# A change to a kernel

A Trainium2 kernel in raw Bass. Each change is traced through the code before it is run; then its result is given, and at the end why.

## The inputs

From the reference program:

~~~python
kernel_name = 'mk_seq_preln_d1_jaxref_r2_8c6c0f'
_drawn_inputs = setup_inputs
def setup_inputs(seed: int=0):
    np.random.seed(seed)
    _w = jnp.asarray
    def _L0_attn_setup():
        import math
        import jax, jax.numpy as jnp
        import numpy as np
        D_MODEL = 512
        NHEAD = 16
        DK = D_MODEL // NHEAD
        FACTOR = 5
        B, L = (4, 4096)
        U = max(1, min(FACTOR * math.ceil(math.log(L + 1)), L))
        key = jax.random.key(seed)
        ks = jax.random.split(key, 10)
        s = 1.0 / math.sqrt(D_MODEL)
        inp = {'x': jax.random.normal(ks[0], (B, L, D_MODEL), dtype=jnp.float32), 'Wq': jax.random.normal(ks[1], (D_MODEL, D_MODEL), dtype=jnp.float32) * s, 'bq': jnp.zeros((D_MODEL,), dtype=jnp.float32), 'Wk': jax.random.normal(ks[2], (D_MODEL, D_MODEL), dtype=jnp.float32) * s, 'bk': jnp.zeros((D_MODEL,), dtype=jnp.float32), 'Wv': jax.random.normal(ks[3], (D_MODEL, D_MODEL), dtype=jnp.float32) * s, 'bv': jnp.zeros((D_MODEL,), dtype=jnp.float32), 'Wo': jax.random.normal(ks[4], (D_MODEL, D_MODEL), dtype=jnp.float32) * s, 'bo': jnp.zeros((D_MODEL,), dtype=jnp.float32), 'idx_k': jax.random.permutation(ks[5], L)[:U].astype(jnp.int32)}
        return inp
    _L0_attn_in = _L0_attn_setup()
    def _L0_ffn_setup():
        import jax, jax.numpy as jnp
        import numpy as np
        B, N, D = (4, 1024, 512)
        SPARSITY = 0.01
        key = jax.random.key(seed)
        k1, k2, k3 = jax.random.split(key, 3)
        x = jax.random.normal(k1, (B, N, D), dtype=jnp.float32)
        spatial = jax.random.normal(k2, (D, D), dtype=jnp.float32) * 0.02
        freq = jnp.fft.fft(spatial, axis=-1)
        k = int(D * SPARSITY)
        mag = jnp.abs(freq)
        kth = jax.lax.top_k(mag, k)[0][:, -1:]
        w_sparse = jnp.where(mag >= kth, freq, 0.0 + 0j)
        bias = jax.random.normal(k3, (D,), dtype=jnp.float32) * 0.01
        return {'x': x, 'w_freq_real': jnp.real(w_sparse).astype(jnp.float32), 'w_freq_imag': jnp.imag(w_sparse).astype(jnp.float32), 'bias': bias}
    _L0_ffn_in = _L0_ffn_setup()
    _d = {'L0_attn_x': _L0_attn_in['x'], 'L0_attn_Wq': _L0_attn_in['Wq'], 'L0_attn_bq': _L0_attn_in['bq'], 'L0_attn_Wk': _L0_attn_in['Wk'], 'L0_attn_bk': _L0_attn_in['bk'], 'L0_attn_Wv': _L0_attn_in['Wv'], 'L0_attn_bv': _L0_attn_in['bv'], 'L0_attn_Wo': _L0_attn_in['Wo'], 'L0_attn_bo': _L0_attn_in['bo'], 'L0_attn_idx_k': _L0_attn_in['idx_k'], 'L0_ffn_w_freq_real': _L0_ffn_in['w_freq_real'], 'L0_ffn_w_freq_imag': _L0_ffn_in['w_freq_imag'], 'L0_ffn_bias': _L0_ffn_in['bias']}
    _x0 = _d['L0_attn_x']
    _d['L0_attn_x'] = jax.random.normal(jax.random.fold_in(jax.random.key(seed), 1), (16, 1024, 512), dtype=_x0.dtype)
    del _x0
    return _d
def setup_inputs(seed=0):
    import zlib
    import numpy as np
    out = dict(_drawn_inputs(seed))
    spreads = {'L0_attn_bq': (0.0, 0.8),
     'L0_attn_bk': (0.0, 0.8),
     'L0_attn_bv': (0.0, 0.1),
     'L0_attn_bo': (0.0, 0.1)}
    factors = {'L0_attn_Wq': 2.695, 'L0_ffn_bias': 8.0}
    for name, (base, spread) in spreads.items():
        noise = np.random.default_rng([zlib.crc32(name.encode()), seed]).standard_normal(out[name].shape)
        drawn = base * np.exp(spread * noise) if base else spread * noise
        out[name] = jnp.asarray(drawn.astype(out[name].dtype))
    for name, factor in factors.items():
        out[name] = (out[name] * factor).astype(out[name].dtype)
    return out
~~~

## The kernel

This version passes the check below. Parts that the changes do not touch are left out, as marked.

~~~python
from contextlib import ExitStack
import numpy as np
import concourse.bass as bass
from concourse import mybir
ALU = mybir.AluOpType
ACT = mybir.ActivationFunctionType
AX_X = mybir.AxisListType.X
AX_XY = mybir.AxisListType.XY
F32 = mybir.dt.float32
F32R = mybir.dt.float32r
F16 = mybir.dt.float16
U32 = mybir.dt.uint32
I32 = mybir.dt.int32
P = 128
EPS = 1e-5
HI, LO = 0, 1
MARK = 2048.0
C_IDENT, C_HEAD, C_QHALF, C_DMASK, C_HROW, C_IDX0 = 0, 128, 132, 136, 200, 208
C_END = 216
def shapes_of(x, idx_k):
    B, L, D = x.shape
    H = 16
    U = idx_k.shape[0] if len(idx_k.shape) == 1 else idx_k.shape[0] * idx_k.shape[1] // B
    return B, L, D, H, D // H, U
def constants(B, L, D, H, DK, U):
    HU = 2 * U
    BASE = (HU + 31) // 32 * 32
# ... lines 28 to 48 left out
    SR, NS = sample_tiles(B, U)
# ... lines 50 to 53 left out
def sample_tiles(B, U):
    SR = max(r for r in range(1, P + 1) if (B * U) % r == 0)
    return SR, B * U // SR
def sample_positions(idx_k, B):
    SR, NS = sample_tiles(B, idx_k.shape[0])
    return np.ascontiguousarray(np.tile(np.asarray(idx_k), B).reshape(NS, SR).T)
def column_tiles(bias):
    return np.ascontiguousarray(np.asarray(bias).reshape(-1, P).T)
def build(nc, x, wq, bq, wk, bk, wv, bv, wo, bo, wfr, wfi, fbias, c32, c16, trig, sbase, spos, out):
    B, L, D, H, DK, U = shapes_of(x, spos)
    LT = L // P
    CT = D // P
    NP_ = H // 2
    HU = 2 * U
    BASE = (HU + 31) // 32 * 32
    KR = BASE + 1
    SW = 4 * U + 4
    SR, NS = sample_tiles(B, U)
    FH = D // 2 + 1
    SCALE = float(DK) ** -0.5
    LAST = B - 1
    q_rows = nc.dram_tensor("q_rows", (L * H, DK), F32, kind="Internal").ap()
    q_by_row = q_rows.rearrange("(t p h) d -> p t (h d)", p=P, h=H)
    x_rows = x.rearrange("b l d -> (b l) d")
    k_samples = nc.dram_tensor("k_samples", (P, CT, B * U), F32, kind="Internal").ap()
    ctx = ExitStack()
    with ctx:
        def sb(name, shape, dt):
            return ctx.enter_context(nc.sbuf_tensor(name, shape, dt))
        def early(name, shape, dt):
            with nc.sbuf_tensor(name, shape, dt) as t:
                return t
        def sem(name):
            return ctx.enter_context(nc.semaphore(name))
        W = {n: sb(f"w_{n}", [P, 2, CT, D], F32R) for n in ("q", "k", "v", "o")}
# ... lines 89 to 95 left out
        TRI = 2 * CT * (FH + 1)
        tri = pre[:, 0:TRI].rearrange("p (t c n) -> p t c n", t=2, c=CT)
        K_AT = (TRI, TRI + D)
        pre_r = early("before_loop_r", [P, 4 * L], F32R)
        XS = TRI + 2 * D
# ... lines 101 to 146 left out
        dense = [ctx.enter_context(nc.psum_tensor(f"dense{k}", [P, 512], F32)) for k in range(2)]
        turn = [ctx.enter_context(nc.psum_tensor(f"turn{k}", [P, 512], F32)) for k in range(2)]
        score = ctx.enter_context(nc.psum_tensor("score", [P, 4, 512], F32))
# ... lines 150 to 178 left out
        eps_added = sem("eps_added")
# ... lines 180 to 248 left out
        SCATTER_AT = {4: 0, 5: 1, 7: 2}
        def dense_order():
            o = [("q", u) for u in range(8)] + [("v", t) for t in range(LT)] + [("k", 2), ("k", 3)]
            for p in range(NP_):
                if p < 4:
                    o.append(("k", 4 + p))
                if p >= 1:
                    o.append(("pv", p - 1))
                if p in SCATTER_AT:
                    o += [("sc", SCATTER_AT[p], h) for h in range(2)]
            o += [("pv", NP_ - 1), ("sc", 3, 0), ("sc", 3, 1)]
            o += [("o", t) for t in range(4, LT)] + [("f", t) for t in range(LT)]
            return o
        BETWEEN = [[] for _ in range(8)]
# ... lines 263 to 270 left out
        FIRST = [k for part in BETWEEN for k in part]
        FIRST_TURNS = [k for k in FIRST if k[0] != "km"]
        FT = len(FIRST_TURNS)
        assert NS % 2 == 0 and FT % 2 == 0 and FIRST_TURNS[-2:] == [("x", LT - 2), ("x", LT - 1)]
        TURNS = {last: {k: n for n, k in enumerate(turn_order(last))} for last in (False, True)}
        DENSES = {k: n for n, k in enumerate(dense_order())}
        TPI, DPI = len(TURNS[False]), len(DENSES)
# ... lines 278 to 298 left out
            def __init__(self, bank, free, full, full_at):
                self.bank, self.free, self.full, self.full_at = bank, free, full, full_at
        def turn_use(key, i, last):
            n = TURNS[last][key]
            names = list(TURNS[last])
            free = taken_of("t", names[n - 2], i) if n >= 2 else (xT_ready, i * LT + LT - 1 + n)
            return Use(turn[(FT + n) % 2], free, turn_full, i * TPI + FT + n + 1)
        def first_turn(*key):
            n = FIRST_TURNS.index(key)
            prev = FIRST_TURNS[n - 2] if n >= 2 else None
            free = taken_of("t", prev, -1 if prev[0] == "x" else 0) if prev else None
            return Use(turn[n % 2], free, turn_full, n + 1)
        def first_dense(k):
            return Use(dense[k % 2], taken_of("d", ("km", k - 2), 0) if k >= 2 else None, dense_full, k + 1)
        def dense_use(key, i):
            n = DENSES[key]
            free = taken_of("d", list(DENSES)[n - 2], i) if n >= 2 else (out_ready, i * LT + n + 1)
            return Use(dense[n % 2], free, dense_full, i * DPI + NS + n + 1)
        def spread(eng, p):
            return eng.tensor_tensor(qx[0:HU, p % 4, :].rearrange("r (x d) -> r x d", d=DK),
                                     qg[0:HU, p, :].unsqueeze(1).broadcast_to([HU, 4, DK]),
                                     cst[0:HU, C_QHALF:C_QHALF + 4].unsqueeze(2).broadcast_to([HU, 4, DK]), ALU.mult)
        def wait_keys(eng, n, i):
            if n < 2:
                eng.wait_ge(k_full, i * 2 + n + 1)
                return score[:, n, :]
            u = dense_use(("k", n), i)
            eng.wait_ge(dense_full, u.full_at)
            return u.bank[:, :]
        def wait_stage(eng, i, b, n):
            eng.wait_ge(stage_in[n % 4], 32 * i + 32 * b + 16 * (n // 4 + 1))
# ... lines 330 to 341 left out
            def weight(n, src):
                if n:
                    sp.wait_ge(weight_lo, n)
                sp.dma_start(prob[:, :, :].rearrange("p a (b n) -> p (a b) n", n=D),
                             src.rearrange("(c p) n -> p c n", p=P)).then_inc(weight_in, 16)
# ... lines 347 to 353 left out
            def first_tile(n):
                sp.wait_ge(norm_done[0], NS + n - 3 if n >= 4 else (NS - 1 - (NS - 1 - n) % 4) + 1)
                sp.dma_start(stage[:, n % 4, :], x[0, n * P:(n + 1) * P, :]).then_inc(stage_in[n % 4], 16)
            def keep(k):
                sp.wait_ge(kst_ready, k + 1)
                sp.dma_start(k_samples[:, :, k * SR:(k + 1) * SR], kst[:, :, k * SR:(k + 1) * SR]).then_inc(kst_stored, 16)
# ... lines 360 to 370 left out
                def next_tile(n):
                    if not last and n < LT:
                        sp.wait_ge(norm_done[0], i * LT + NS + LT + n - 3)
                        sp.dma_start(stage[:, n % 4, :], x[i + 1, n * P:(n + 1) * P, :]).then_inc(stage_in[n % 4], 16)
# ... lines 375 to 399 left out
        def standing(eng):
            eng.nop(nofuse=True)
        @block.gpsimd
        def _(pool):
# ... lines 404 to 407 left out
            def sample_rows(k):
                if k >= 4:
                    pool.wait_ge(norm_done[0], k - 3)
                    standing(pool)
                pool.indirect_dma_start(stage[0:SR, k % 4, :], None, x_rows[:, :],
                                        bass.IndirectOffsetOnAxis(ap=soffu[0:SR, k:k + 1], axis=0)).then_inc(sampled_in[k % 4], 16)
            def power(which, count, nth, n, rows):
                pool.wait_ge(mean_ready[which], count + 1)
                standing(pool)
                pool.tensor_scalar(vep[which][0:rows, n:n + 1], mv[which][0:rows, n, 1:2], EPS, 1.0,
                                   ALU.add, ALU.mult).then_inc(eps_added, 1)
                pool.wait_ge(eps_added, nth + 1)
                pool.tensor_tensor(rstd[which][0:rows, n:n + 1], vep[which][0:rows, n:n + 1],
                                   mhalf[0:rows, :], ALU.pow).then_inc(powered, 1)
                pool.wait_ge(powered, nth + 1)
                standing(pool)
                pool.tensor_scalar(nmr[which][0:rows, n:n + 1], mv[which][0:rows, n, 0:1], -1.0,
                                   rstd[which][0:rows, n:n + 1], ALU.mult, ALU.mult).then_inc(rstd_ready[which], 1)
# ... lines 426 to 437 left out
            PER = 2 * LT
            def batch(i, last):
                tiles = [0]
                def rstd1(n):
                    if not last and n < LT:
                        power(0, i * LT + NS + LT + n, i * PER + NS + LT + tiles[0], n, P)
                        tiles[0] += 1
                def rstd2(t):
                    power(1, i * LT + t, i * PER + NS + LT + tiles[0], t, P)
                    tiles[0] += 1
                def add_fb(t):
                    pool.wait_ge(norm_done[1], i * LT + t + 1)
                    pool.tensor_tensor(v_x1[:, t, :], v_x1[:, t, :], fb_b[:, :], ALU.add).then_inc(fb_added, 1)
# ... lines 451 to 460 left out
                def onehot(p):
                    if p >= 4 and p % 2 == 0:
                        pool.wait_ge(dense_full, dense_use(("sc", p // 2 - 2, 1), i).full_at)
                        standing(pool)
                    pool.tensor_scalar(oh[0:KR, p % 4, :], cst16[0:KR, 0:L], idxc[0:KR, p:p + 1], None,
                                       ALU.is_equal).then_inc(oh_ready, 1)
# ... lines 467 to 474 left out
                def add_bo(t):
                    pool.wait_ge(xres_in[t], i * 16 + 16)
                    pool.tensor_tensor(v_x1[:, t, :], v_x1[:, t, :], bo_b[:, :], ALU.add).then_inc(bo_added, 1)
# ... lines 478 to 488 left out
        def _(act):
            def wstage():
                return prob[:, :, :].rearrange("p a (b n) -> p (a b) n", n=D)
            def weight(n):
                act.wait_ge(weight_in, 16 * (n + 1))
                nc.scalar.activation(W["kqvo"[n]][:, HI], wstage(), ACT.Copy).then_inc(weight_hi, 1)
            def hi_of_turn(u, dst, done):
                act.wait_ge(turn_full, u.full_at)
                nc.scalar.activation(dst, u.bank[:, :].rearrange("p (c l) -> p c l", c=CT)[:, :, 0:dst.shape[-1]],
                                     ACT.Copy).then_inc(done, 1)
            def normal(which, count, n, src, dst, rows):
                act.wait_ge(rstd_ready[which], count + 1)
                nc.scalar.activation(dst, src, ACT.Identity, scale=rstd[which][0:rows, n:n + 1],
                                     bias=nmr[which][0:rows, n:n + 1]).then_inc(norm_done[which], 1)
            def xT_dst(n):
                return xT[:, HI, :, n * P:(n + 1) * P]
            def first_norm(m):
                s_, n = (True, m) if m < NS else (False, m - NS)
                if m >= 2:
                    key = ("s", m - 2) if m - 2 < NS else ("x", m - 2 - NS)
                    act.wait_ge(turn_full, first_turn(*key).full_at)
                rows = SR if s_ else P
                normal(0, m, n % LT, stage[0:rows, n % 4, :], xn1[0:rows, n % 2, :], rows)
# ... lines 512 to 558 left out
            def batch(i, last):
                T = lambda *k: turn_use(k, i, last)
                Dn = lambda *k: dense_use(k, i)
                def q_out(n):
                    d = Dn("q", n)
                    act.wait_ge(dense_full, d.full_at)
                    if n >= 2:
                        act.wait_ge(turn_full, T("q", n - 2).full_at)
                    nc.scalar.activation(q_e[:, n % 2, :], d.bank[:, :], ACT.Identity,
                                         bias=bq_c[:, n // 2:n // 2 + 1]).then_inc(qT_ready, 1)
                def qrow_out(n):
                    d = T("q", n)
                    act.wait_ge(turn_full, d.full_at)
                    if n >= 2:
                        act.wait_ge(q_stored[n % 2], i * 64 + 16 * (n // 2))
                    nc.scalar.activation(q_e[:, 2 + n % 2, :], d.bank[:, :], ACT.Copy).then_inc(qrow_ready, 1)
# ... lines 575 to 579 left out
                def v_out(t):
                    d = Dn("v", t)
                    act.wait_ge(dense_full, d.full_at)
                    if t == 0:
                        act.wait_ge(out_stored, i * 16 * LT + 16)
                    nc.scalar.activation(v_x1[:, t, :], d.bank[:, :], ACT.Copy).then_inc(v_ready, 1)
                for t in range(LT):
                    v_out(t)
                def k_out(n):
                    g, half = n // 2, n % 2
                    bank = wait_keys(act, n, i)
                    for e in range(2):
                        r_ = slice(64 * e, 64 * e + 64)
                        m = nc.scalar.activation(kp[r_, 2 * (g % 2) + e, half * 512:half * 512 + 512],
                                                 bank[r_, :], ACT.Identity, bias=bk_c[r_, g:g + 1])
                    m.then_inc(k_hi, 1)
                def qt_out(p):
                    u = T("qt", p)
                    act.wait_ge(turn_full, u.full_at)
                    if p >= 4:
                        act.wait_ge(s_full, i * NP_ + p - 3)
                    nc.scalar.activation(qtT[:, p % 4, HI, :], u.bank[:, 0:HU], ACT.Copy).then_inc(qtT_hi, 1)
                def exps(p):
                    act.wait_ge(negmax_ready, i * NP_ + p + 1)
                    if p >= 2:
                        act.wait_ge(turn_full, T("p", p - 2, 1).full_at)
                    nc.scalar.activation(prob[0:HU, p % 2, :], score[0:HU, 2 * (p % 2):2 * (p % 2) + 2, :], ACT.Exp,
                                         bias=negmax[0:HU, p % 2, 1:2], scale=SCALE,
                                         accum_out=psum_[0:HU, p % 2, 0:1]).then_inc(exp_done, 1)
                def pT_out(p):
                    for h in range(2):
                        u = T("p", p, h)
                        act.wait_ge(turn_full, u.full_at)
                        nc.scalar.activation(pT[:, p % 2, 4 * h:4 * h + 4, 0:HU],
                                             u.bank[:, :].rearrange("p (t r) -> p t r", t=4)[:, :, 0:HU],
                                             ACT.Copy).then_inc(pT_ready, 1)
                def sc_out(g):
                    for h in range(2):
                        d = Dn("sc", g, h)
                        act.wait_ge(dense_full, d.full_at)
                        nc.scalar.activation(xT[:, HI, g, h * 512:h * 512 + 512], d.bank[:, :],
                                             ACT.Copy).then_inc(ctx_hi, 1)
                def norm1(n):
                    if last or n >= LT:
                        return
                    if n >= 2:
                        act.wait_ge(turn_full, T("x", n - 2).full_at)
                    normal(0, i * LT + NS + LT + n, n, stage[:, n % 4, :], xn1[:, n % 2, :], P)
# ... lines 628 to 649 left out
                def x2_out(t):
                    hi_of_turn(T("x2", t), x2T[:, t % 2, HI, :, :], x2T_hi)
                def norm2(t):
                    if t >= LT:
                        return
                    if t >= 2:
                        act.wait_ge(turn_full, T("x2", t - 2).full_at)
                    normal(1, i * LT + t, t, v_x1[:, t, :], xn2[:, t % 2, :], P)
# ... lines 658 to 672 left out
        def _(pe):
            mm = nc.tensor.matmul
            def three_pass(dst, pairs, between=None):
                todo = [(l[a], r[b]) for l, r in pairs for a, b in ((HI, HI), (HI, LO), (LO, HI))]
                for n, (l, r) in enumerate(todo):
                    if between and n == len(todo) // 2:
                        between()
                    m = mm(dst, l, r, start=(n == 0), stop=(n == len(todo) - 1))
                return m
            def turn_tile(u, src, rows, ncol=CT):
                if u.free:
                    pe.wait_ge(*u.free)
                if rows < P:
                    standing(pe)
                for c in range(ncol):
                    m = nc.tensor.transpose(u.bank[:, c * P:c * P + rows], src[0:rows, c * P:(c + 1) * P],
                                            ident[0:rows, 0:rows])
                m.then_inc(turn_full, 1)
# ... lines 691 to 748 left out
            def batch(i, last):
                T = lambda *k: turn_use(k, i, last)
                Dn = lambda *k: dense_use(k, i)
                def q_proj(n):
                    g, half = n // 2, n % 2
                    d = Dn("q", n)
                    pe.wait_ge(*d.free)
                    if n < 2:
                        pe.wait_ge(xT_ready, i * LT + 4 * (half + 1))
                    three_pass(d.bank[:, :],
                               [([W["q"][:, a, c, g * P:(g + 1) * P] for a in (HI, LO)],
                                 [xT[:, a, c, half * 512:half * 512 + 512] for a in (HI, LO)])
                                for c in range(CT)]).then_inc(dense_full, 1)
# ... lines 762 to 782 left out
                def v_proj(t):
                    d = Dn("v", t)
                    pe.wait_ge(*d.free)
                    three_pass(d.bank[:, :],
                               [([xT[:, a, c, t * P:(t + 1) * P] for a in (HI, LO)],
                                 [W["v"][:, a, c, :] for a in (HI, LO)]) for c in range(CT)]).then_inc(dense_full, 1)
                def k_proj(n, between=None):
                    g, half = n // 2, n % 2
                    if n < 2:
                        pe.wait_ge(top_struck, i * 5 + 1)
                        bank, full = score[:, n, :], k_full
                    else:
                        pe.wait_ge(*Dn("k", n).free)
                        bank, full = Dn("k", n).bank[:, :], dense_full
                    three_pass(bank,
                               [([W["k"][:, a, c, g * P:(g + 1) * P] for a in (HI, LO)],
                                 [xT[:, a, c, half * 512:half * 512 + 512] for a in (HI, LO)])
                                for c in range(CT)], between).then_inc(full, 1)
# ... lines 801 to 816 left out
                def qt_turn(p):
                    u = T("qt", p)
                    pe.wait_ge(*u.free)
                    if p < 4:
                        pe.wait_ge(qx_ready, i * 4 + p + 1)
                    else:
                        pe.wait_ge(qx_pool, i * 4 + p - 3)
                    nc.tensor.transpose(u.bank[:, 0:HU], qx[0:HU, p % 4, :], ident[0:HU, 0:HU]).then_inc(turn_full, 1)
                def qk(p):
                    g = p // 2
                    pe.wait_ge(qtT_ready, i * NP_ + p + 1)
                    pe.wait_ge(k_ready, i * 8 + 2 * g + 2)
                    if p >= 2:
                        pe.wait_ge(exp_done, i * NP_ + p - 1)
                    for h in range(2):
                        for a in (HI, LO):
                            m = mm(score[0:HU, 2 * (p % 2) + h, :], qtT[:, p % 4, a, :],
                                   kp[:, p % 4, h * 512:h * 512 + 512], start=(a == HI), stop=(a == LO))
                    m.then_inc(s_full, 1)
                def p_turn(p):
                    pe.wait_ge(prob_ready, i * NP_ + p + 1)
                    for h in range(2):
                        u = T("p", p, h)
                        pe.wait_ge(*u.free)
                        for t in range(4):
                            m = nc.tensor.transpose(u.bank[:, t * P:t * P + HU],
                                                    prob[0:HU, p % 2, (4 * h + t) * P:(4 * h + t + 1) * P],
                                                    ident[0:HU, 0:HU])
                        m.then_inc(turn_full, 1)
                def pv(p):
                    d = Dn("pv", p)
                    pe.wait_ge(*d.free)
                    pe.wait_ge(pT_ready, i * 2 * NP_ + 2 * p + 2)
                    if p == 0:
                        pe.wait_ge(v_ready, i * LT + LT)
                    for t in range(LT):
                        m = mm(d.bank[0:KR, 0:2 * DK], pT[:, p % 2, t, 0:KR], v_x1[:, t, p * 2 * DK:(p + 1) * 2 * DK],
                               start=(t == 0), stop=(t == LT - 1))
                    m.then_inc(dense_full, 1)
                def scatter(g):
                    pe.wait_ge(delta_ready, i * NP_ + 2 * g + 2)
                    pe.wait_ge(oh_ready, i * NP_ + 2 * g + 2)
                    for h in range(2):
                        d = Dn("sc", g, h)
                        pe.wait_ge(*d.free)
                        for n, (e, a) in enumerate(((0, HI), (0, LO), (1, HI), (1, LO))):
                            m = mm(d.bank[:, :], delta[0:KR, g % 2, e, a, :], oh[0:KR, 2 * (g % 2) + e, h * 512:h * 512 + 512],
                                   start=(n == 0), stop=(n == 3))
                        m.then_inc(dense_full, 1)
                def o_part(t, groups):
                    if groups[0] == 0 and t % 2 == 0:
                        pe.wait_ge(exp_done, i * NP_ + NP_ - 1 + t // 2)
                    if t == 0:
                        pe.wait_ge(ctx_ready, i * 8 + {0: 4, 2: 6, 3: 7}[groups[0]])
                    todo = [(a, b, g) for g in groups for a, b in ((HI, HI), (HI, LO), (LO, HI))]
                    for n, (a, b, g) in enumerate(todo):
                        m = mm(score[:, t, :], xT[:, a, g, t * P:(t + 1) * P], W["o"][:, b, g, :],
                               start=(g == 0 and n == 0), stop=(g == CT - 1 and n == len(todo) - 1))
                    if groups[-1] == CT - 1:
                        m.then_inc(o_full, 1)
# ... lines 877 to 903 left out
                def o_proj(t):
                    d = Dn("o", t)
                    pe.wait_ge(*d.free)
                    if t == 4:
                        pe.wait_ge(ctx_ready, i * 8 + 8)
                    three_pass(d.bank[:, :],
                               [([xT[:, a, g, t * P:(t + 1) * P] for a in (HI, LO)],
                                 [W["o"][:, a, g, :] for a in (HI, LO)]) for g in range(CT)]).then_inc(dense_full, 1)
                def x2_turn(t):
                    pe.wait_ge(norm_done[1], i * LT + t + 1)
                    turn_tile(T("x2", t), xn2[:, t % 2, :], P)
                def x_turn(n):
                    pe.wait_ge(norm_done[0], i * LT + NS + LT + n + 1)
                    turn_tile(T("x", n), xn1[:, n % 2, :], P)
                def fourier(t):
                    d = Dn("f", t)
                    pe.wait_ge(*d.free)
                    if t == 0:
                        pe.wait_ge(g_lo, 4)
                    pe.wait_ge(x2T_ready, i * LT + t + 1)
                    three_pass(d.bank[:, :],
                               [([x2T[:, t % 2, a, c, :] for a in (HI, LO)],
                                 [W["g"][:, a, c, :] for a in (HI, LO)]) for c in range(CT)]).then_inc(dense_full, 1)
# ... lines 927 to 944 left out
        def _(dve):
            v = nc.vector
            counted = [0, 0]
            def stats(which, n, src, rows):
                v.bn_stats(bst[0:rows, which, n, :], src).then_inc(stats_done, 1)
                counted[1] += 1
                dve.wait_ge(stats_done, counted[0] + counted[1])
                standing(dve)
                v.bn_aggr(mv[which][0:rows, n, :], bst[0:rows, which, n, :]).then_inc(mean_ready[which], 1)
            def lo_of_turn(u, hi, lo, hi_sem, hi_at, done):
                dve.wait_ge(hi_sem, hi_at)
                v.tensor_tensor(lo, u.bank[:, :].rearrange("p (c l) -> p c l", c=CT)[:, :, 0:lo.shape[-1]],
                                hi.bitcast(F32), ALU.subtract).then_inc(done, 1)
            def xT_lo(u, n, at):
                cols_ = slice(n * P, (n + 1) * P)
                lo_of_turn(u, xT[:, HI, :, cols_], xT[:, LO, :, cols_], xT_hi, at, xT_ready)
# ... lines 961 to 974 left out
            def first_stats(m):
                if m < NS:
                    dve.wait_ge(sampled_in[m % 4], 16 * (m // 4 + 1))
                    stats(0, m, stage[0:SR, m % 4, :], SR)
                elif m < NS + LT:
                    n = m - NS
                    wait_stage(dve, 0, 0, n)
                    if n < NS:
                        dve.wait_ge(norm_done[0], n + 1)
                    stats(0, n, stage[:, n % 4, :], P)
            def weight(n):
                w = "kqvo"[n]
                dve.wait_ge(weight_hi, n + 1)
                v.tensor_tensor(W[w][:, LO], prob[:, :, :].rearrange("p a (b n) -> p (a b) n", n=D),
                                W[w][:, HI].bitcast(F32), ALU.subtract).then_inc(weight_lo, 1)
            up, down = slice(1, FH - 1), slice(D - 1, D // 2, -1)
            def g_join(j):
                if j < 4:
                    dve.wait_ge(g_copied, 2 * j + 1)
                    v.tensor_tensor(v_x1[:, j, 0:FH], score[:, 0, 0:FH], scr[:, 0:FH], ALU.add)
                    v.tensor_tensor(v_x1[:, j, down], score[:, 0, up], scr[:, up], ALU.subtract)
                    dve.wait_ge(g_copied, 2 * j + 2)
                    v.tensor_tensor(v_x1[:, 4 + j, 0:FH], score[:, 2, 0:FH], scr[:, 258:258 + FH], ALU.subtract)
                    v.scalar_tensor_tensor(v_x1[:, 4 + j, down], score[:, 2, up], -1.0, scr[:, 259:258 + FH - 1],
                                           ALU.mult, ALU.subtract).then_inc(g_joined, 1)
                else:
                    dve.wait_ge(g_copied, 8 + j - 3)
                    bank = 2 * (j % 2)
                    if j > 4:
                        dve.wait_ge(g_lo, j - 4)
                    v.scalar_tensor_tensor(scr[:, 0:FH], score[:, bank, 0:FH], 1.0 / D, scr[:, 516:516 + FH],
                                           ALU.mult, ALU.add)
                    v.scalar_tensor_tensor(scr[:, down], score[:, bank, up], 1.0 / D, scr[:, 517:516 + FH - 1],
                                           ALU.mult, ALU.subtract).then_inc(g_joined, 1)
                    dve.wait_ge(g_hi, j - 3)
                    v.tensor_tensor(W["g"][:, LO, j - 4, :], scr[:, 0:D], W["g"][:, HI, j - 4, :].bitcast(F32),
                                    ALU.subtract).then_inc(g_lo, 1)
            def first_work(key):
                kind, k = key
                if kind == "s":
                    xs = (xs0, xs1)[k % 2]
                    lo_of_turn(first_turn(*key), xs[:, HI], xs[:, LO], xs_hi, k + 1, xs_ready)
                    first_stats(k + 4)
                elif kind == "x":
                    xT_lo(first_turn(*key), k, k + 1)
                    first_stats(NS + k + 4)
            for j in range(8):
                g_join(j)
                if j == 0:
                    first_stats(0), first_stats(1), first_stats(2), first_stats(3)
                    dve.wait_ge(bias_in, 80)
                    for c in range(CT):
                        m = v.tensor_copy(xn2[:, 0, :][:, c * P:(c + 1) * P],
                                          bv_c[:, c:c + 1].broadcast_to([P, P]))
                    m.then_inc(bv_spread, 1)
                    dve.wait_ge(consts_in, 32)
                    v.tensor_copy(idxc[:, :], cst[:, C_IDX0:C_IDX0 + NP_]).then_inc(soff_step, 1)
                if j < 2:
                    weight(j)
                if j == 3:
                    weight(2)
                if j == 5:
                    weight(3)
                for key in BETWEEN[j]:
                    first_work(key)
            dve.wait_ge(bo_full, 1)
            v.tensor_tensor(bo_b[:, :], score[:, 0, :], bo_b[:, :], ALU.add).then_inc(bo_ready, 1)
            def batch(i, last):
                T = lambda *k: turn_use(k, i, last)
                Dn = lambda *k: dense_use(k, i)
                counted[:] = [i * 2 * LT + NS + LT, 0]
                dve.wait_ge(ks_in, i * 16 + 16)
                for h in range(4):
                    v.tensor_scalar(kbd[:, :, h * U:(h + 1) * U], ks[:, :, 0:U], cst[:, C_HEAD + h:C_HEAD + h + 1],
                                    SCALE, ALU.mult, ALU.mult).then_inc(kbd_step, 1)
                dve.wait_ge(kbd_step, i * 5 + 4)
                v.tensor_reduce(ksum[:, :, :], kbd[:, :, 0:4 * U].rearrange("p g (h u) -> p g h u", h=4), AX_X,
                                ALU.add).then_inc(kbd_step, 1)
                dve.wait_ge(kbd_step, i * 5 + 5)
                v.tensor_scalar(kbd[:, :, 4 * U:SW], ksum[:, :, :], 1.0 / U, None, ALU.mult).then_inc(kbd_ready, 1)
                def bn1(n):
                    if last or n >= LT:
                        return
                    wait_stage(dve, i, 1, n)
                    stats(0, n, stage[:, n % 4, :], P)
                for n in range(8):
                    g, half = n // 2, n % 2
                    for b in range(2):
                        use = 2 * n + b
                        t0 = half * 4 + 2 * b
                        s = score[:, use % 4, 0:2 * SW].rearrange("p (t k) -> p t k", t=2)
                        dve.wait_ge(m_full, i * 16 + use + 1)
                        mslot = mval[:, t0:t0 + 2, 4 * g:4 * g + 4]
                        v.tensor_reduce(mslot, s[:, :, 0:4 * U].rearrange("p t (h u) -> p t h u", h=4), AX_X,
                                        ALU.max).then_inc(m_max, 1)
                        dve.wait_ge(m_max, i * 16 + use + 1)
                        v.tensor_tensor(mslot, mslot, s[:, :, 4 * U:SW], ALU.subtract).then_inc(m_free, 1)
                    if 2 <= n < 6:
                        bn1(n - 2)
                dve.wait_ge(mT_full, i + 1)
                for r in range(6):
                    r8 = slice(8 * r, 8 * r + 8)
                    src = score[0:H, 0:2, :].rearrange("h a l -> h (a l)") if r == 0 else mT[:, :]
                    if r:
                        dve.wait_ge(top_struck, i * 5 + r)
                    standing(dve)
                    v.max(top_v[:, r8], src).then_inc(top_max, 1)
                    dve.wait_ge(top_max, i * 6 + r + 1)
                    standing(dve)
                    v.max_index(top_i[:, r8], top_v[:, r8], src).then_inc(top_found, 1)
                    if r < 5:
                        v.match_replace(mT[:, :], top_v[:, r8], src, -3.0e38).then_inc(top_struck, 1)
                dve.wait_ge(top_found, i * 6 + 6)
                v.tensor_copy(top_f[:, :], top_i[:, :]).then_inc(top_float, 1)
                dve.wait_ge(top_float, i + 1)
                v.tensor_tensor(rsel[:, :, :], top_f[:, 0:U].unsqueeze(1).broadcast_to([H, H, U]),
                                cst16[0:H, L:L + H * U].rearrange("h (a u) -> h a u", a=H), ALU.mult
                                ).then_inc(rsel_ready, 1)
                def k_lo(n):
                    bank = score[:, n, :] if n < 2 else Dn("k", n).bank
                    g, half = n // 2, n % 2
                    cols_ = slice(half * 512, half * 512 + 512)
                    dve.wait_ge(k_hi, i * 8 + n + 1)
                    for e in range(2):
                        r_, to = slice(64 * e, 64 * e + 64), slice(64 - 64 * e, 128 - 64 * e)
                        slot = 2 * (g % 2) + e
                        m = v.scalar_tensor_tensor(kp[to, slot, cols_], bank[r_, :], bk_c[r_, g:g + 1],
                                                   kp[r_, slot, cols_].bitcast(F32), ALU.add, ALU.subtract)
                    m.then_inc(k_ready, 1)
                dve.wait_ge(idx_full, i + 1)
                cols = score[0:HU, 2, 0:2 * NP_].rearrange("r (p two) -> r p two", two=2)[:, :, 0]
                v.tensor_copy(idxc[0:HU, :], cols).then_inc(idxc_ready, 1)
                v.scalar_tensor_tensor(qidx[0:HU, :], cols, float(H), cst[0:HU, C_HROW:C_HROW + NP_], ALU.mult,
                                       ALU.add).then_inc(qidx_ready, 1)
                def spread_q(p):
                    dve.wait_ge(q_gathered[p], i * 16 + 16)
                    spread(v, p).then_inc(qx_ready, 1)
                def row_max(p):
                    dve.wait_ge(s_full, i * NP_ + p + 1)
                    v.tensor_reduce(negmax[0:HU, p % 2, 0:1], score[0:HU, 2 * (p % 2):2 * (p % 2) + 2, :],
                                    AX_XY, ALU.max).then_inc(s_max, 1)
                    dve.wait_ge(s_max, i * NP_ + p + 1)
                    v.tensor_scalar(negmax[0:HU, p % 2, 1:2], negmax[0:HU, p % 2, 0:1], -SCALE, None,
                                    ALU.mult).then_inc(negmax_ready, 1)
                def weights(p):
                    dve.wait_ge(exp_done, i * NP_ + p + 1)
                    v.reciprocal(psum_[0:HU, p % 2, 1:2], psum_[0:HU, p % 2, 0:1]).then_inc(recip_done, 1)
                    dve.wait_ge(recip_done, i * NP_ + p + 1)
                    v.tensor_scalar(prob[0:HU, p % 2, :], prob[0:HU, p % 2, :], psum_[0:HU, p % 2, 1:2], -1.0 / L,
                                    ALU.mult, ALU.add).then_inc(prob_ready, 1)
                def delta_of(p):
                    g, e = p // 2, p % 2
                    d = Dn("pv", p)
                    cols_ = slice(e * 2 * DK, (e + 1) * 2 * DK)
                    dve.wait_ge(dense_full, d.full_at)
                    v.tensor_tensor(dtmp[0:KR, e, :], d.bank[0:KR, 0:2 * DK], cst[0:KR, C_DMASK:C_DMASK + 2 * DK],
                                    ALU.mult).then_inc(dtmp_ready, 1)
                    dve.wait_ge(dtmp_ready, i * NP_ + p + 1)
                    v.tensor_copy(delta[0:KR, g % 2, e, HI, cols_], dtmp[0:KR, e, :]).then_inc(delta_hi, 1)
                    dve.wait_ge(delta_hi, i * NP_ + p + 1)
                    v.tensor_tensor(delta[0:KR, g % 2, e, LO, cols_], dtmp[0:KR, e, :],
                                    delta[0:KR, g % 2, e, HI, cols_].bitcast(F32), ALU.subtract).then_inc(delta_ready, 1)
                def ctx_lo(g):
                    for h in range(2):
                        d = Dn("sc", g, h)
                        cols_ = slice(h * 512, h * 512 + 512)
                        dve.wait_ge(ctx_hi, i * 8 + 2 * g + h + 1)
                        v.tensor_tensor(xT[:, LO, g, cols_], d.bank[:, :], xT[:, HI, g, cols_].bitcast(F32),
                                        ALU.subtract).then_inc(ctx_ready, 1)
                def qt_lo(p):
                    u = T("qt", p)
                    dve.wait_ge(qtT_hi, i * NP_ + p + 1)
                    v.tensor_tensor(qtT[:, p % 4, LO, :], u.bank[:, 0:HU], qtT[:, p % 4, HI, :].bitcast(F32),
                                    ALU.subtract).then_inc(qtT_ready, 1)
                k_lo(0), k_lo(1)
                spread_q(0), spread_q(1)
                qt_lo(0)
                k_lo(2)
                qt_lo(1), spread_q(2), spread_q(3)
                row_max(0), qt_lo(2), k_lo(3), qt_lo(3), weights(0), row_max(1)
                for p in range(1, NP_):
                    if p + 1 < NP_:
                        row_max(p + 1)
                    if p == 1:
                        k_lo(4)
                    if p + 3 < NP_:
                        qt_lo(p + 3)
                    weights(p)
                    if p >= 4:
                        delta_of(p - 1)
                    elif p >= 2:
                        delta_of(p - 2)
                    if p < 4:
                        k_lo(4 + p)
                    if p == 3:
                        delta_of(2)
                    if p in SCATTER_AT:
                        ctx_lo(SCATTER_AT[p])
                delta_of(NP_ - 1)
                ctx_lo(3)
                def res1(t):
                    if t < 4:
                        bank = score[:, t, :]
                        dve.wait_ge(o_full, i * 4 + t + 1)
                    else:
                        bank = Dn("o", t).bank[:, :]
                        dve.wait_ge(dense_full, Dn("o", t).full_at)
                    dve.wait_ge(bo_added, i * LT + t + 1)
                    v.tensor_tensor(v_x1[:, t, :], bank, v_x1[:, t, :], ALU.add).then_inc(x1_ready, 1)
                    dve.wait_ge(x1_ready, i * LT + t + 1)
                    stats(1, t, v_x1[:, t, :], P)
                def x2_lo(t):
                    u = T("x2", t)
                    dve.wait_ge(x2T_hi, i * LT + t + 1)
                    v.tensor_tensor(x2T[:, t % 2, LO, :, :], u.bank[:, :].rearrange("p (c l) -> p c l", c=CT),
                                    x2T[:, t % 2, HI, :, :].bitcast(F32), ALU.subtract).then_inc(x2T_ready, 1)
                def fin_out(t):
                    d = Dn("f", t)
                    dve.wait_ge(dense_full, d.full_at)
                    dve.wait_ge(fb_added, i * LT + t + 1)
                    v.tensor_tensor(v_x1[:, t, :], d.bank[:, :], v_x1[:, t, :], ALU.add).then_inc(out_ready, 1)
                for t in range(6):
                    res1(t)
                x2_lo(0), res1(6), x2_lo(1), res1(7)
                for t in range(LT):
                    fin_out(t)
                    if t + 2 < LT:
                        x2_lo(t + 2)
                    if not last:
                        xT_lo(T("x", t), t, i * LT + LT + t + 1)
                    bn1(t + 4)
            dve.wait_ge(cleared, 4)
            with dve.Fori(0, LAST) as i:
                batch(i, False)
            batch(LAST, True)
_INS = ["x", "wq", "bq", "wk", "bk", "wv", "bv", "wo", "bo", "wfr", "wfi", "fbias", "c32", "c16", "trig", "sbase", "spos"]
def kernel(L0_attn_x, L0_attn_Wq, L0_attn_bq, L0_attn_Wk, L0_attn_bk, L0_attn_Wv, L0_attn_bv, L0_attn_Wo,
           L0_attn_bo, L0_attn_idx_k, L0_ffn_w_freq_real, L0_ffn_w_freq_imag, L0_ffn_bias):
    import concourse.bacc as bacc
    from concourse.bass_utils import run_bass_kernel_spmd
    x = np.ascontiguousarray(L0_attn_x)
    idx_k = np.ascontiguousarray(L0_attn_idx_k)
    c32, c16, trig, sbase = constants(*shapes_of(x, idx_k))
    turned = [np.ascontiguousarray(np.asarray(w).T) for w in (L0_attn_Wq, L0_attn_Wk, L0_attn_Wv, L0_attn_Wo)]
    bq, bk, bv = [column_tiles(b) for b in (L0_attn_bq, L0_attn_bk, L0_attn_bv)]
    values = [x, turned[0], bq, turned[1], bk, turned[2], bv, turned[3], L0_attn_bo,
              L0_ffn_w_freq_real, L0_ffn_w_freq_imag, L0_ffn_bias, c32, c16, trig, sbase,
              sample_positions(idx_k, x.shape[0])]
    nc = bacc.Bacc("TRN2", target_bir_lowering=False, num_devices=1, dynamic_dma_scratch_size=8192)
    arrays, args = {}, []
    for name, a in zip(_INS, values):
        a = np.ascontiguousarray(a)
        arrays[f"in_{name}"] = a
        args.append(nc.dram_tensor(f"in_{name}", a.shape, mybir.dt.from_np(a.dtype), kind="ExternalInput").ap())
    out = nc.dram_tensor("out", x.shape, F32, kind="ExternalOutput").ap()
    build(nc, *args, out)
    r = run_bass_kernel_spmd(nc, [arrays], core_ids=[0])
    return r.results[0]["out"]
~~~

## The check

Each version is built for the chip and then run in the instruction-level simulator with its race detector on. The run must end, and the outputs must be finite and agree with the reference within bounds. A version can fail by a data race, a semaphore race, a deadlock, NaN or inf, wrong values, a read of memory that it has not written, or a refusal by the build. The simulator fills memory that was never written with NaN and refuses most reads of bytes that still belong to an earlier tile. The race detector takes semaphore waits and drains, with what follows from them, as order. Queue order serves between TensorE's matmuls and transposes, except in the row-tile case below; on another engine it does not order a compute instruction's write after an earlier compute instruction's read, whatever the distance. It also counts as data races, when nothing orders them, two engines on one PSUM bank and 32-partition quadrant, reads included; two matmuls from different row tiles of one tiling mode into one bank and quadrant; and two Pool instructions in which different Q7 cores both read or both write the same 16 partitions, the cores being counted from each operand's start partition. A wait on an engine's compute instruction covers its earlier compute instructions. Most reads of SBUF or PSUM bytes last written under another tensor's name are refused, padding included.

## Change 1, to the kernel above

~~~diff
--- before.py
+++ after.py
@@ -1181,6 +1181,7 @@
                         dve.wait_ge(dense_full, Dn("o", t).full_at)
                     dve.wait_ge(bo_added, i * LT + t + 1)
                     v.tensor_tensor(v_x1[:, t, :], bank, v_x1[:, t, :], ALU.add).then_inc(x1_ready, 1)
+                def bn2(t):
                     dve.wait_ge(x1_ready, i * LT + t + 1)
                     stats(1, t, v_x1[:, t, :], P)
                 def x2_lo(t):
@@ -1195,7 +1196,11 @@
                     v.tensor_tensor(v_x1[:, t, :], d.bank[:, :], v_x1[:, t, :], ALU.add).then_inc(out_ready, 1)
                 for t in range(6):
                     res1(t)
-                x2_lo(0), res1(6), x2_lo(1), res1(7)
+                    if t != 3:
+                        bn2(t)
+                    if t == 4:
+                        bn2(3)
+                x2_lo(0), res1(6), bn2(6), x2_lo(1), res1(7), bn2(7)
                 for t in range(LT):
                     fin_out(t)
                     if t + 2 < LT:
~~~

### Trace

1. The diff, hunk by hunk.
 - Hunk 1 ends `res1(t)` after the add that increments `x1_ready`. It moves the wait on `x1_ready` and `stats(1, t, v_x1[:, t, :], P)` into a new `bn2(t)`. Buffers: `v_x1`, `bst[:, 1, t, :]`, `mv[1][:, t, :]`. Semaphores: `x1_ready`, `stats_done`, `mean_ready[1]`.
 - Hunk 2, loop: `bn2(t)` follows `res1(t)` except at t = 3; at t = 4, `bn2(3)` follows `bn2(4)`.
 - Hunk 2, tail: `bn2(6)` and `bn2(7)` are placed directly after `res1(6)` and `res1(7)`.

2. The DVE order that results, run by hand: r0 b0, r1 b1, r2 b2, r3, r4 b4 b3, r5 b5, `x2_lo(0)`, r6 b6, `x2_lo(1)`, r7 b7. Only tile 3's statistics move; tiles 0–2 and 5–7 keep their positions. All eight calls remain.

3. Can `bn2` read `v_x1` too early? It waits `x1_ready >= i * LT + t + 1`. For i = 0, `bn2(4)` waits for 5, which the add of tile 4 supplies. `bn2(3)` waits for 4, which the add of tile 3 supplies, since x1 increments still come in order 0, 1, …, 7. Reads of `v_x1` are ordered after their writes.

4. Does the `stats_done` count still match? `stats` increments `counted[1]` at issue and waits `stats_done >= counted[0] + counted[1]`. The count follows issue order and not t. For i = 0, call it S before tile 0's statistics: `bn2(4)` waits for S + 4 and `bn2(3)` for S + 5, each met by its own `bn_stats`. `bst` is indexed by n, so the slots differ. Closed.

5. Can `res1(4)` ahead of `bn2(3)` make a cycle? `res1(4)` waits for `dense_full` of `("o", 4)`. That use's bank belonged two uses earlier to `("sc", 3, 0)`, read by `ctx_lo(3)`, which the DVE issues before any `res1`. `o_proj(4)` waits `ctx_ready >= i * 8 + 8`, also supplied by `ctx_lo(3)`. `bo_added` comes from Pool's `add_bo`, which waits on `xres_in`. None of these printed waits needs tile 3's statistics. Pool's exact call order and the full text of `taken_of` are partly left out, so nothing more is claimed here.

6. Who consumes `mean_ready[1]`, and by what index? Pool's `power(1, i * LT + t, …, t, P)` waits `mean_ready[which] >= count + 1`, then reads `mv[which][0:rows, n, 1:2]` with n = t. The threshold therefore means "the (t+1)th increment", which must be the increment of tile t.
 - The increments for i = 0 come from `bn_aggr` in the new order: tile 0 → 1, tile 1 → 2, tile 2 → 3, tile 4 → 4, tile 3 → 5, tile 5 → 6, tile 6 → 7, tile 7 → 8.
 - t = 2 waits for 3: tile 2 is done. Correct.
 - t = 3 waits for 4: met by tile 4's `bn_aggr`. Pool may then read `mv[1][:, 3, 1:2]`, while tile 3's `bn_stats` and `bn_aggr` come later on the DVE.
 - t = 4 waits for 5: met by tile 3's `bn_aggr`, which covers tile 4's earlier one. Harmless.
 - t = 7 waits for 8: harmless.

7. Does another edge order Pool's tile 3 read after that write? Within `power`, later waits are `eps_added` and `powered`, both Pool's own increments. `standing(pool)` is a nop on Pool and waits for no DVE instruction. `bo_added` work waits on `xres_in`, and `add_fb(t)` waits for `norm_done[1]`, which itself follows Pool's `rstd_ready`. A wait on `mean_ready[1] >= 4` covers DVE work up to tile 4's `bn_aggr` and nothing after it. The Trainium skill's big-picture page says that engines run in parallel and synchronize only through semaphores, so the write of `mv[1][:, 3, :]` and both Pool reads (variance, and mean in the `nmr` line) are unordered.

8. What does the read return? In batch 0, if Pool gets there first, it reads whatever preceded tile 3's first statistics; whether anything clears `mv[1]` lies in left-out lines. In batches 1 to 3 it would be the prior batch's mean and variance. If Pool arrives late, values are right by luck but the pair is still unordered.

9. Weighing: the reordered `mean_ready[1]` increments leave tile 3's `mv[1]` read and write without order in every batch, on every schedule. A read of unwritten bytes or wrong values are consequences that depend on timing and are second. No deadlock or build refusal shows in the printed lines. The forecast is a data race between Pool's `power` read and the DVE's `bn_aggr` write on tile 3.

Verdict before the run: it fails with a data race (chance of passing: 3 in 100).

### Result

The version failed with a data race.

~~~text
RaceCondition: Single-core race (core 0)
WRITE(mv1) without proper synchronization with prior op READ(mv1) which is Pool instruction #106, but this WRITE is only synchronized with Pool instructions through #100.
Prior Instruction I-663 :  PL TensorScalarPtr out=[dt.float32@vep1_set+3:[[8, 128], [1, 1]]] in=[dt.float32@mv1_set+7:[[16, 128], [1, 1]], 0.00001, 1] op0=AluOpType.add reverse0=False op1=AluOpType.mult reverse1=False apply_transpose=False is_tensor_scalar_addr=False is_scalar_tensor_tensor=False is_tensor_tensor_scan=False negate_second_output=False  update:S[eps_added]++1
Current Instruction I-4966 : DVE BNStatsAggregate out=[dt.float32@mv1_set+6:[[16, 128], [1, 2]]] in=[dt.float32@bst_set+66:[[96, 128], [1, 6]]]  update:S[mean_ready1]++1
~~~

## Trying a fix

Step 6 found it: `mv1_set+6` and `+7` are tile 3's pair. Pool's variance read #106 took tile 4's increment as its fourth, so the DVE's WRITE I-4966 comes unordered. The repair must increment `mean_ready[1]` in tile order, keeping `bn2(3)` behind `res1(4)`.

~~~diff
--- before.py
+++ after.py
@@ -1197,8 +1197,8 @@
                 for t in range(6):
                     res1(t)
+                    if t == 4:
+                        bn2(3)
                     if t != 3:
                         bn2(t)
-                    if t == 4:
-                        bn2(3)
                 x2_lo(0), res1(6), bn2(6), x2_lo(1), res1(7), bn2(7)
                 for t in range(LT):
~~~

The order becomes r3, r4, b3, b4, so the fourth increment of `mean_ready[1]` again follows tile 3's write. `stats_done` counts in issue order and stays matched. The new risk is that Pool's tile 3 statistics still wait behind `res1(4)`, but the failed run reached them with the same dependence, so a cycle is unlikely. A race in left-out lines remains a small risk. Chance of passing: 95 in 100.

The patched version passed the check.

The passing run confirms that tile order of the increments removes the race; the patched version was not run on a chip. The patch cures the fault and adds no wait. It gives up the placing of `bn2(3)` behind `bn2(4)`, but keeps it behind `res1(4)`. Incrementing in tile order is one repair and not the only one, as "must" in the text before the patch has it: Pool's threshold for tile 3 could instead have been raised by one, to match the changed order. The forecast's argument against a cycle, which rested partly on left-out Pool lines, is borne out.

## Why change 1 failed

The deciding rule comes from the code: a wait on `mean_ready[1]` counts increments and not tiles, and Pool's threshold for tile t is met by the batch's (t+1)th increment, whichever tile's `bn_aggr` carries it. Before the change, `res1(t)` ended with `stats(1, t, …)` and was issued in tile order, so number and tile agreed.

A chip would be harmed: the Trainium skill's big-picture page says engines synchronize only through semaphores, so Pool may compute tile 3's `rstd` and `nmr` from old or partly written statistics (not run).

The trace in hindsight. The forecast before the first run was right, and by the real cause. Step 6 decided it, and step 7 found no other edge.

Step 8 is false in "In batches 1 to 3": `x` is redrawn as (16, 1024, 512), so B is 16 and the later batches are 1 to 15. The thresholds of step 4 and the bank of `("o", 4)` in step 5 recount correctly.

Steps 5 and 8 rested partly on left-out lines (Pool's call order, `taken_of`, any clearing of `mv[1]`) and said so. The first result settles that Pool's read can come before the write. The patched version's pass shows that `res1(4)` ahead of tile 3's statistics makes no cycle in the simulator.

To carry over. When a change reorders producers that increment one shared counter, list the increments in the new order and check each consumer's threshold against the slot that it reads, not just against the total.
